# A change to a kernel

A Trainium2 kernel in raw Bass. Each change is traced through the code before it is run; then its result is given, and at the end why.

## The inputs

The reference program's inputs, by name, type and shape:

~~~text
x: float32 [2, 1024, 256]
ctx_1024: float32 [2, 77, 256]
g_xattn: float32 [2]
g_ffn: float32 [2]
L0_xattn_W: float32 [256, 256]
L0_xattn_b: float32 [256]
L0_ffn_ln1_g: float32 [256]
L0_ffn_ln1_b: float32 [256]
L0_ffn_w1: float32 [1024, 256]
L0_ffn_b1: float32 [1024]
L0_ffn_ln2_g: float32 [1024]
L0_ffn_ln2_b: float32 [1024]
L0_ffn_w2: float32 [256, 1024]
L0_ffn_b2: float32 [256]
L1_xattn_Wk1: float32 [256, 256]
L1_xattn_Wq1: float32 [256, 256]
L1_xattn_Wv1: float32 [256, 256]
L1_xattn_Wk2: float32 [256, 256]
L1_xattn_Wq2: float32 [256, 256]
L1_xattn_Wv2: float32 [256, 256]
L1_xattn_W1: float32 [256, 256]
L1_xattn_b1: float32 [256]
L1_xattn_W2: float32 [256, 256]
L1_xattn_b2: float32 [256]
L1_xattn_gamma: float32 [256]
L1_xattn_beta: float32 [256]
L1_ffn_Wg: float32 [256, 8]
L1_ffn_bg: float32 [8]
L1_ffn_W1: float32 [8, 256, 1024]
L1_ffn_b1: float32 [8, 1024]
L1_ffn_W2: float32 [8, 1024, 256]
L1_ffn_b2: float32 [8, 256]
~~~

## The kernel

This version passes the check below. Parts that the changes do not touch are left out, as marked.

~~~python
from contextlib import ExitStack
import concourse.bass as bass
from concourse import mybir
F32 = mybir.dt.float32
BF16 = mybir.dt.bfloat16
I32 = mybir.dt.int32
U32 = mybir.dt.uint32
ALU = mybir.AluOpType
ACT = mybir.ActivationFunctionType
X = mybir.AxisListType.X
P = 128
MAGIC = 1.5 * 2.0 ** 23
# ... lines 13 to 15 left out
def gated_blocks_kernel(
    nc: bass.Bass, x, ctx_in, g_xattn, g_ffn,
# ... lines 18 to 20 left out
):
    B, S, D = x.shape
    C = ctx_in.shape[1]
    H = w1.shape[0]
    E = Wg.shape[1]
    DC, HC = D // P, H // P
# ... lines 27 to 32 left out
    K = 2
    SLOTS = B * S * K
    TILES = (SLOTS + E * (P - 1)) // P
    U = 3
    TURN = 2 * U
    assert D == 256 and S == 1024 and H == 1024 and TILES % U == 0 and TB == GB * G
    EW = 2 * DC * H + 2 * HC * D
# ... lines 40 to 47 left out
    with ExitStack() as stack:
        def sem(name):
            return stack.enter_context(nc.semaphore(name))
        def keep(name, shape, dt=F32):
            return stack.enter_context(nc.sbuf_tensor(name, shape, dt))
        ps = stack.enter_context(nc.psum_tensor("ps", [P, 8, 512], F32))
        def bank(k):
            return ps[:, k, :]
        def bank16(k):
            return ps[:, k, :].bitcast(BF16)
# ... lines 58 to 68 left out
        expert_b1 = keep("expert_b1", [P, E * HC])
# ... lines 70 to 76 left out
        def expert_w2(e, part):
            base = 2 * DC * H + part * HC * D
            return EWS[:, e, base:base + HC * D].rearrange("p (m d) -> p m d", m=HC)
        def block_parts(e, k):
            if k < EBLK // 2:
                return expert_w1(e, 0)[:, k, :], expert_w1(e, 1)[:, k, :]
            m = (k - EBLK // 2) * (HC // 2)
            return tuple(expert_w2(e, part)[:, m:m + HC // 2, :].rearrange("p m d -> p (m d)")
# ... lines 85 to 96 left out
        def sb3(name, shape, dt=F32):
            return early3.enter_context(nc.sbuf_tensor(name, shape, dt))
# ... lines 99 to 108 left out
        def sb12(name, shape, dt=F32):
            return st12.enter_context(nc.sbuf_tensor(name, shape, dt))
        T1 = sb12("T1", [P, DC, H], BF16)
        T2 = sb12("T2", [P, HC, D], BF16)
# ... lines 113 to 125 left out
        bias_rows = bias_rows[0:E * HC + DC, :]
# ... lines 127 to 129 left out
        w1_s = borrowed[:, 0:2 * HC * D].bitcast(F32).rearrange("p (c d) -> p c d", c=HC)
        t1_s = borrowed[:, 2 * HC * D:3 * HC * D].rearrange("p (c d) -> p c d", c=HC)
        t2_s = borrowed[:, 3 * HC * D:4 * HC * D].rearrange("p (c d) -> p c d", c=DC)
        w2_s = stage_in[:]
        s1 = ExitStack()
        def sb1(name, shape, dt=F32):
            return s1.enter_context(nc.sbuf_tensor(name, shape, dt))
# ... lines 137 to 156 left out
        def sb2(name, shape, dt=F32):
            return s2.enter_context(nc.sbuf_tensor(name, shape, dt))
        q2 = sb2("q2", [P, 2, H], BF16)
        q2T = sb2("q2T", [P, 2, HC, P], BF16)
# ... lines 161 to 183 left out
        def sb3o(name, shape, dt=F32):
            return s3.enter_context(nc.sbuf_tensor(name, shape, dt))
# ... lines 186 to 189 left out
        rowsum = sb3o("rowsum", [P, TB])
        rowinv = sb3o("rowinv", [P, TB])
        top3 = sb3o("top3", [P, GB, G])
        total3 = sb3o("total3", [P, GB, G])
        p2T = sb3o("p2T", [C, GB, G * P])
        s3.close()
        early3.close()
        s5 = ExitStack()
        def sb5(name, shape, dt=F32):
            return s5.enter_context(nc.sbuf_tensor(name, shape, dt))
        NTK = NT * K
        weight = sb5("weight", [P, NT, K])
        src_row = sb5("src_row", [P, TILES], I32)
        dst_row = sb5("dst_row", [P, TILES], I32)
        tile_expert = sb5("tile_expert", [P, TILES], I32)
        pe_exp = sb5("pe_exp", [P, NT, E])
        gsum = sb5("gsum", [P, NT])
        gtop = sb5("gtop", [P, NT, 8])
        gidx = sb5("gidx", [P, NT, 8], U32)
        gidx_f = sb5("gidx_f", [P, NT, K])
        onehot = sb5("onehot", [P, NT, K, E])
        count = sb5("count", [P, NT, E])
        tiles_upto = sb5("tiles_upto", [P, 2, NT, E])
        denom = sb5("denom", [P, NT])
        combine = sb5("combine", [P, NT, E])
        combineT = sb5("combineT", [E, NT, P])
        strictly_lower = sb5("strictly_lower", [P, P])
        ones5 = sb5("ones5", [P, P])
        iota_e = sb5("iota_e", [P, E])
        iota_p = sb5("iota_p", [P, P])
        iota_j = sb5("iota_j", [P, TILES])
        code_in = sb5("code_in", [P, NT, K])
        code_tile = sb5("code_tile", [P, NT, K])
        etiles = sb5("etiles", [P, E])
        eend = sb5("eend", [P, 2, E])
        prefix = sb5("prefix", [P, NT, E])
        place = sb5("place", [P, NT, K])
        picked = sb5("picked", [P, NT, K, E])
# ... lines 228 to 234 stand in the diff
        dst_f = sb5("dst_f", [P, TILES])
        ended = sb5("ended", [P, TILES, E])
        tile_expert_f = sb5("tile_expert_f", [P, TILES])
        src_now = sb5("src_now", [P, U], I32)
        dst_now = sb5("dst_now", [P, U], I32)
        rows_in = sb5("rows_in", [P, U, 2 * D], BF16)
        xT = sb5("xT", [P, U, 2, DC, P], BF16)
        hid = sb5("hid", [P, 2, HC * P])
        hot_lo = hid[:, 0, :].bitcast(BF16).rearrange("p (u k n) -> p u k n", u=2, k=8)
        hid16 = sb5("hid16", [P, 2, 2, HC, P], BF16)
        rows_out = sb5("rows_out", [P, U, D])
        s5.close()
        both = EWS[:, 0, :].bitcast(F32).rearrange("p (g j k d) -> p g j k d", g=2, j=G, k=K)
        stage_done, waited_alone = sem("stage_done"), sem("waited_alone")
        in_x = [sem(f"in_x{g}") for g in range(NG)]
        in_first, in_w12, in_w, in_gates = sem("in_first"), sem("in_w12"), sem("in_w"), sem("in_gates")
        in_vec, in_vec2, in_late = sem("in_vec"), sem("in_vec2"), sem("in_late")
        block_in = [sem("block_in0"), sem("block_in1")]
        block_high, block_split = sem("block_high"), sem("block_split")
        const_made, gates_made = sem("const_made"), sem("gates_made")
        su_psum, su_copied, su_abs, su_scale, su_rounded, su_tern = (sem(n) for n in (
            "su_psum", "su_copied", "su_abs", "su_scale", "su_rounded", "su_tern"))
        a_moments, a_rstd, a_h, a_hT = (sem(n) for n in ("a_moments", "a_rstd", "a_h", "a_hT"))
        a_shifted, a_probs, a_pT, a_total, a_relu, a_centred = (sem(n) for n in (
            "a_shifted", "a_probs", "a_pT", "a_total", "a_relu", "a_centred"))
        a_rounded, a_q, a_qT, a_b2 = (sem(n) for n in ("a_rounded", "a_q", "a_qT", "a_b2"))
        f_diag, f_hidden, f_gelu, f_mean, f_sq, f_rstd = (sem(n) for n in (
            "f_diag", "f_hidden", "f_gelu", "f_mean", "f_sq", "f_rstd"))
        f_scaled, f_q, f_qT_psum, f_qT, f_y = (sem(n) for n in (
            "f_scaled", "f_q", "f_qT_psum", "f_qT", "f_y"))
        c_moments, c_rstd, c_n, c_nT_psum, c_nT = (sem(n) for n in (
            "c_moments", "c_rstd", "c_n", "c_nT_psum", "c_nT"))
        c_qm_psum, c_qm, c_vp_psum, c_vp = (sem(n) for n in ("c_qm_psum", "c_qm", "c_vp_psum", "c_vp"))
        c_scores, c_max, c_exp, c_pT_psum, c_pT, c_att, c_acc = (sem(n) for n in (
            "c_scores", "c_max", "c_exp", "c_pT_psum", "c_pT", "c_att", "c_acc"))
        d_moments = [sem(f"d_moments{g}") for g in range(GB)]
        d_rstd = [sem(f"d_rstd{g}") for g in range(GB)]
        d_shift, d_exp, d_pT, d_norm2, d_nT, d_bias = (sem(n) for n in (
            "d_shift", "d_exp", "d_pT", "d_norm2", "d_nT", "d_bias"))
        d_pre, d_hT, d_norm3, d_relu, d_n4, d_hi, d_lo, d_n4T, d_stored = (sem(n) for n in (
            "d_pre", "d_hT", "d_norm3", "d_relu", "d_n4", "d_hi", "d_lo", "d_n4T", "d_stored"))
        r_const, r_exp, r_count, r_prefix, r_hot, r_hot_used, r_code, r_rows, r_expert = (
            sem(n) for n in ("r_const", "r_exp", "r_count", "r_prefix", "r_hot", "r_hot_used",
                             "r_code", "r_rows", "r_expert"))
        r_shift, r_combine, r_cT_psum, r_cT, r_b2, r_b2_in = (sem(n) for n in (
            "r_shift", "r_combine", "r_cT_psum", "r_cT", "r_b2", "r_b2_in"))
# ... lines 281 to 288 stand in the diff
            eng.wait_ge(s, n)
            eng.sem_inc(waited_alone, 1)
        def stage_end(eng, n):
            eng.drain().then_inc(stage_done, 1)
            wait_alone(eng, stage_done, 5 * n)
        END_1, END_2, END_3, END_5 = 1, 2, 3, 4
        class Ring:
            def __init__(self, name, first, size, steps, groups):
                self.first, self.size, self.steps, self.groups = first, size, steps, groups
                self.full = [sem(f"{name}_full{k}") for k in range(size)]
                self.read = [sem(f"{name}_read{k}") for k in range(size)]
            def use(self, turn, g, what, half=0):
                use = turn * self.groups * sum(size for _, size in self.steps)
                for name, size in self.steps:
                    if name == what:
                        return use + g * size + half
                    use += self.groups * size
            def bank(self, *which):
                return bank(self.first + self.use(*which) % self.size)
            def wait(self, eng, *which):
                n = self.use(*which)
                eng.wait_ge(self.full[n % self.size], n // self.size + 1)
            def free(self, *which):
                return self.read[self.use(*which) % self.size]
            def fill(self, eng, *which):
                n = self.use(*which)
                if n >= self.size:
                    eng.wait_ge(self.read[n % self.size], n // self.size)
                return self.bank(*which), self.full[n % self.size]
        a_ring = Ring("a_ring", 0, 6, (("hT", 2), ("scores", 1), ("pT", 1), ("att", 2), ("qT", 1)), NG)
        d_ring = Ring("d_ring", 5, 3, (("pT", 1), ("att", 2), ("nT", 2), ("pre", 2), ("ff", 2), ("n4T", 2),
                                       ("logits", 1)), GB)
        def cols(ap, n):
            return ap.unsqueeze(len(ap.shape)).to_broadcast(list(ap.shape) + [n])
        def rows4(ap):
            return ap.unsqueeze(1).to_broadcast([P, G, ap.shape[-1]])
        B2_BANKS = (4, 6, 0, 4)
        LATE = (E - 1 - EARLY) * EBLK
        SU_TRANSPOSED = {1: "W", 5: "Wq1", 6: "Wk1", 7: "Wq2", 8: "Wv1"}
        block = stack.enter_context(nc.Block())
        @block.sync
        def _(sp):
            def vec(dst, src, s):
                sp.dma_start(dst, src.partition_broadcast(P)).then_inc(s, 16)
            def mat(dst, src, s):
                sp.dma_start(dst, src.rearrange("(c p) n -> p c n", p=P)).then_inc(s, 16)
# ... lines 335 to 351 left out
            sp.dma_start(bias_rows[0:E * HC, :], e1b.rearrange("e (m p) -> (e m) p", p=P)).then_inc(in_w, 16)
            sp.dma_start(bias_rows[E * HC:E * HC + DC, :], f1b.rearrange("(c p) -> c p", p=P)).then_inc(in_w, 16)
# ... lines 354 to 356 left out
            for dst, src in ((F1_s, F1), (F2_s, F2), (Wg_s, Wg)):
                mat(dst[:], src, in_late)
            sp.dma_start(e2b_s[:], e2b).then_inc(in_late, 16)
            for dst, src in ((f2b_s, f2b), (gamma_s, gamma), (beta_s, beta), (bg_s, bg)):
                vec(dst[:], src, in_late)
            def load_block(n, e, k):
# ... lines 363 to 365 left out
                else:
                    f0 = (k - EBLK // 2) * (HC // 2) * P
                    sp.dma_start(stage_in[:, s, :].rearrange("p (m d) -> p m d", m=HC // 2),
                                 E2[e, f0:f0 + HC // 2 * P, :].rearrange("(m p) d -> p m d", p=P)
# ... lines 370 to 421 left out
        def _(pool):
# ... lines 423 to 437 left out
            def rsqrt(dst, var, a, c, half, done):
                pool.tensor_scalar(dst, var, a, c, ALU.mult, ALU.add)
                pool.drain()
                pool.tensor_tensor(dst, dst, half, ALU.pow).then_inc(done, 1)
            def split_block(n, e, k):
                hi, lo = block_parts(e, k)
                pool.wait_ge(block_high, EBLK * n + k + 1)
                pool.tensor_tensor(lo, stage_in[:, k % 2, :], hi, ALU.subtract).then_inc(block_split, 1)
# ... lines 446 to 458 left out
            for n, w_s in enumerate((w1_s, w2_s)):
# ... lines 460 to 489 left out
            def split_late(first, end):
                for at in range(first, end):
# ... lines 492 to 538 left out
            pool.iota(iota_j[:], pattern=[[1, TILES]], base=0, channel_multiplier=0,
# ... lines 540 to 552 left out
            def gather(j, u):
                wait_alone(pool, m_src, j + 1)
                pool.indirect_dma_start(
                    out=rows_in[:, u, :], out_offset=None, in_=split_rows,
                    in_offset=bass.IndirectOffsetOnAxis(ap=src_now[:, u:u + 1], axis=0)).then_inc(m_rows[u], 16)
            def scatter(j, u, before):
                wait_alone(pool, m_y, j + 1)
                if before is not None:
                    wait_alone(pool, m_out[(u - 1) % U], before)
                pool.indirect_dma_start(
                    out=choice_rows, out_offset=bass.IndirectOffsetOnAxis(ap=dst_now[:, u:u + 1], axis=0),
                    in_=rows_out[:, u, :], in_offset=None).then_inc(m_out[u], 16)
            for u in range(U):
                gather(u, u)
            gather(U, 0)
            scatter(0, 0, None)
            with pool.Fori(0, TILES // U - 2) as i:
                for k in range(1, U + 1):
                    gather(U * (i + 1) + k, k % U)
                    scatter(U * i + k, k % U, 16 * (i + 1))
            for j in range(TILES - 2 * U + 1, TILES):
                if j + U < TILES:
                    gather(j + U, j % U)
                scatter(j, j % U, 16 * ((j - 1) // U + 1))
            for u in range(U):
                pool.wait_ge(m_out[u], 16 * (TILES // U))
            stage_end(pool, END_5)
        @block.scalar
        def _(act):
            def high_block(n, e, k):
                act.wait_ge(block_in[k % 2], 16 * ((EBLK // 2) * n + k // 2 + 1))
                act.activation(block_parts(e, k)[0], stage_in[:, k % 2, :], ACT.Copy).then_inc(block_high, 1)
            su_to = {
                0: lambda at: (act.activation(ctxT.rearrange("p c b k -> p (c b k)"), at[:, 0:DC * B * C], ACT.Copy),),
                3: lambda at: (act.activation(tqT[:].rearrange("p b c k -> p (b c k)"), at[:, 0:DC * B * C], ACT.Copy),),
                4: lambda at: (act.activation(w_sum, at[:, 0:2], ACT.Copy),),
                9: lambda at: (act.activation(expert_b1[:], at[:, 0:E * HC], ACT.Copy),
                               act.activation(f1b_s[:], at[:, E * HC:E * HC + DC], ACT.Copy)),
                10: lambda at: (act.activation(K2T.rearrange("p c k -> p (c k)"), at[:, 0:DC * B * C], ACT.Copy),),
                11: lambda at: (act.activation(V2[:].rearrange("p b d -> p (b d)"), at[0:C, :], ACT.Copy),),
                12: lambda at: (act.activation(M1[:].rearrange("p c d -> p (c d)"), at, ACT.Copy),),
                13: lambda at: (act.activation(A2.rearrange("p c k -> p (c k)"), at[:, 0:DC * B * C], ACT.Copy,
                                               scale=float(C) ** -0.5),),
            }
            def su_copy(n):
# ... lines 598 to 601 left out
                elif n in SU_TRANSPOSED:
                    act.activation(raw[SU_TRANSPOSED[n] + "T"].rearrange("p c d -> p (c d)"), at, ACT.Copy)
                elif n == 14:
                    for b in range(B):
                        act.activation(WVA[:, b, :, D:DV], at[:, 0:DC * B * C].rearrange(
                            "p (c b k) -> p c b k", c=DC, b=B)[:, :, b, :], ACT.Copy)
                        act.activation(WVA[:, b, :, 0:D], raw["Wv1"], ACT.Copy)
                elif n < 17:
                    act.activation(T1[:, n - 15, :], bank16(6 + n % 2), ACT.Copy)
                else:
                    m = 4 * (n - 17)
                    act.activation(T2[:, m:m + 4, :].rearrange("p m d -> p (m d)"), bank16(6 + n % 2), ACT.Copy)
                act.drain().then_inc(su_copied, 1)
            def a_copy(g, what, dst, n, done):
                for c in range(n):
                    a_ring.wait(act, 0, g, what, c)
                    src = a_ring.bank(0, g, what, c)[0:dst(c).shape[0], :]
                    act.activation(dst(c), src.bitcast(BF16) if what == "qT" else src, ACT.Copy
# ... lines 620 to 656 left out
            for n, (w_s, t_s) in enumerate(((w1_s, t1_s), (w2_s, t2_s))):
                act.wait_ge(su_rounded, n + 1)
                act.activation(t_s.rearrange("p a b -> p (a b)"), w_s.rearrange("p a b -> p (a b)"), ACT.Sign,
                               bias=minus_magic[:]).then_inc(su_tern, 1)
# ... lines 661 to 665 left out
            def gelu(t, u):
                act.wait_ge(f_hidden, t + 1)
                act.activation(y2[:, u, :], ps[:, 2 * u:2 * u + 2, :].rearrange("p a n -> p (a n)"),
                               ACT.Gelu, scale=act_scale[:, u:u + 1],
                               accum_out=ysum[:, u:u + 1]).then_inc(f_gelu, 1)
            def square(t, u):
                act.wait_ge(f_mean, t + 1)
                act.activation(square_out[:, u, :], y2[:, u, :], ACT.Square, bias=neg_mean[:, u:u + 1],
                               accum_out=ysq[:, u:u + 1]).then_inc(f_sq, 1)
            def stage2_tile(t, u, ahead, e, k):
# ... lines 676 to 678 left out
                act.activation(q2T[:, u, :, :].rearrange("p m n -> p (m n)"), bank16(4 + u),
                               ACT.Copy).then_inc(f_qT, 1)
# ... lines 681 to 696 left out
            def c_copy_nT(b, g):
                act.wait_ge(c_nT_psum, GB * b + g + 1)
                for c in range(DC):
                    last = act.activation(nT[:, c, g * 512:(g + 1) * 512], bank(DC * g + c), ACT.Copy)
                last.then_inc(c_nT, 1)
            def c_copy_qm(b, k):
                o, g = k % DC, k // DC
                act.wait_ge(c_qm_psum, DC * GB * b + k + 1)
                act.activation(QmT[:, o, g * 512:(g + 1) * 512], bank((4 + k) % 5), ACT.Copy,
                               scale=float(S) ** -0.5).then_inc(c_qm, 1)
            def c_copy_vp(b, i):
                act.wait_ge(c_vp_psum, TB * b + i + 1)
                act.activation(VP[:, i, :], bank((8 + i) % 5)[:, 0:DV], ACT.Copy).then_inc(c_vp, 1)
            def c_tile(b, i):
# ... lines 711 to 714 left out
                act.activation(Pr[:, 0:L], ps[:, 0:2, :].rearrange("p a n -> p (a n)")[:, 0:L], ACT.Exp,
                               bias=negmax[:, i:i + 1], accum_out=rowsum[:, i:i + 1]).then_inc(c_exp, 1)
                act.wait_ge(c_pT_psum, TB * b + i + 1)
                act.activation(PT[:, 0:L], ps[:, 2:4, :].rearrange("p a n -> p (a n)")[:, 0:L],
                               ACT.Copy).then_inc(c_pT, 1)
# ... lines 720 to 722 left out
            def d_copy(b, g, what, dst, n, done, **how):
                for c in range(n):
                    d_ring.wait(act, b, g, what, c)
                    src = d_ring.bank(b, g, what, c)
                    bias = {"bias": how["bias"][:, c:c + 1]} if how else {}
                    act.activation(dst(c), src[0:dst(c).shape[0], :], ACT.Identity if how else ACT.Copy, **bias
# ... lines 729 to 734 left out
            def d_copy_pre(b, g):
                if b:
                    act.wait_ge(d_stored, 16 * GB * b)
                d_copy(b, g, "pre", lambda c: preT[:, g, c, :], DC, d_pre, bias=f1b_s)
# ... lines 739 to 743 left out
            def d_high(b, g):
                act.wait_ge(d_n4, GB * b + g + 1)
                act.activation(split3[:, g, :, 0:D], acc[:, b, g, :, :], ACT.Copy).then_inc(d_hi, 1)
# ... lines 747 to 766 left out
                    c_tile(b, i)
                    if y < 0:
                        continue
                    if i < 2:
                        d_copy_nT(y, i)
                    elif i == 2:
                        d_copy_pre(y, 0)
                    elif i == 3:
                        d_copy_pre(y, 1)
                    elif i == 5:
                        d_relu_norm3(y, 0)
                    elif i == 6:
                        d_relu_norm3(y, 1)
                    elif i == 7:
                        d_high(y, 0)
                        d_high(y, 1)
                if y >= 0:
                    d_copy_n4T(y, 0)
                    d_copy_n4T(y, 1)
            def high_late(first, end):
                for at in range(first, end):
                    n = EARLY + at // EBLK
                    high_block(n, ORDER[n], at % EBLK)
            for part in (d_exponential, d_copy_pT, d_copy_nT, d_copy_pre, d_relu_norm3, d_high, d_copy_n4T):
                if part == d_copy_nT:
                    act.wait_ge(c_acc, TB * B)
                    high_late(0, 6)
                elif part == d_relu_norm3:
                    high_late(6, LATE)
                for g in range(GB):
                    part(B - 1, g)
            stage_end(act, END_3)
            act.wait_ge(r_shift, 1)
            act.activation(pe_exp[:], pe_exp[:], ACT.Exp).then_inc(r_exp, 1)
            act.wait_ge(r_cT_psum, 1)
            for n in range(NT // 4):
                last = act.activation(combineT[:, 4 * n:4 * n + 4, :].rearrange("e t p -> e (t p)"),
                                      ps[0:E, 4 + n, :], ACT.Copy)
# ... lines 805 to 817 stand in the diff
            with act.Fori(0, TILES // TURN) as i:
                for q in range(TURN):
                    hidden(TURN * i + q, q % 2, expert_of(TURN * i + q))
            for j in range(TILES // TURN * TURN, TILES):
                hidden(j, j % 2, expert_of(j))
            stage_end(act, END_5)
        @block.vector
        def _(dve):
            def group_moments(tile_of, k, done):
                for j in range(G):
                    dve.bn_stats(stats[:, j, :], tile_of(j))
                dve.drain()
                for j in range(G):
                    dve.bn_aggr(moments[:, k, j, :], stats[:, j, :])
                dve.drain().then_inc(done, 1)
            def normalise(out_of, tile_of, k):
                for j in range(G):
                    dve.tensor_scalar(out_of(j), tile_of(j), moments[:, k, j, 0:1], rstd[:, k, j:j + 1],
                                      ALU.subtract, ALU.mult)
                dve.drain()
            def res_tile(g):
                return lambda j: res[:, G * g + j, :]
            for g in range(NG):
                dve.wait_ge(in_x[g], 16)
                group_moments(res_tile(g), g, a_moments)
            for g in range(NG):
                dve.wait_ge(a_rstd, g + 1)
                normalise(lambda j: h1[:, g, j, :], res_tile(g), g)
                dve.drain().then_inc(a_h, 1)
                if g == 0:
                    dve.wait_ge(su_psum, 3)
                    dve.tensor_tensor(tq[:], bank(6)[0:C, :].rearrange("p (b d) -> p b d", b=B),
                                      Wb_s[0:C, :].unsqueeze(1).to_broadcast([C, B, D]), ALU.add)
                    dve.drain().then_inc(su_copied, 1)
            for g in range(NG):
                a_ring.wait(dve, 0, g, "scores")
                sc = a_ring.bank(0, g, "scores")[:, 0:G * C].rearrange("p (j k) -> p j k", j=G)
                dve.tensor_reduce(top[:, g, :], sc, X, ALU.max)
                dve.drain()
                dve.tensor_tensor(probs[:, g, :, :], sc, cols(top[:, g, :], C), ALU.subtract)
# ... lines 858 to 872 left out
            for g in range(NG):
# ... lines 874 to 878 left out
                for j in range(G):
                    last = dve.scalar_tensor_tensor(h1[:, g, j, :], res[:, G * g + j, :],
                                                    moments[:, g, j, 0:1], ln1_g_s[:], ALU.subtract, ALU.mult)
                last.then_inc(a_centred, 1)
            for g in range(NG):
                dve.wait_ge(a_rstd, NG + g + 1)
                u, at = h1[:, g, :, :], slice(G * g, G * (g + 1))
# ... lines 886 to 906 left out
            def make_diag(t, u):
                dve.tensor_scalar(diag[:, u, :], ident[:], inverse1[:, bass.ds(t, 1)], None, ALU.mult)
                dve.tensor_copy(act_scale[:, u:u + 1], scale1[:, bass.ds(t, 1)])
                dve.drain().then_inc(f_diag, 1)
            def finish(t, u):
                dve.wait_ge(f_y, t + 1)
                r = res[:, bass.ds(t, 1), :].rearrange("p o d -> p (o d)")
# ... lines 914 to 979 left out
            def c_tile(b, i):
                L = (i + 1) * P
                dve.wait_ge(c_scores, TB * b + i + 1)
                dve.tensor_reduce(negmax[:, i:i + 1], ps[:, 0:2, :].rearrange("p a n -> p (a n)")[:, 0:L],
# ... lines 984 to 986 left out
            def d_shift_scores(b, g):
# ... lines 988 to 990 left out
                dve.tensor_tensor(s2raw[:, b, g, :, :], s2raw[:, b, g, :, :], cols(top3[:, g, :], C),
                                  ALU.subtract).then_inc(d_shift, 1)
            def norm_start(b, g):
                group_moments(lambda j: acc[:, b, g, j, :], GB + g, d_moments[g])
                for j in range(G):
                    a = acc[:, b, g, j, :]
                    dve.scalar_tensor_tensor(a, a, moments[:, GB + g, j, 0:1], gamma_s[:],
                                             ALU.subtract, ALU.mult)
# ... lines 999 to 1004 left out
            def halves(b, g, what):
# ... lines 1006 to 1008 left out
            def d_attended(b, g):
# ... lines 1010 to 1014 left out
                for h, at, read in halves(b, g, "att"):
# ... lines 1016 to 1032 left out
            def d_fed_forward(b, g):
                dve.wait_ge(d_bias, GB * b + g + 1)
                for h, at, read in halves(b, g, "ff"):
# ... lines 1036 to 1052 left out
            def d_low(b, g):
                dve.wait_ge(d_hi, GB * b + g + 1)
                dve.tensor_tensor(split3[:, g, :, D:2 * D], acc[:, b, g, :, :], split3[:, g, :, 0:D],
                                  ALU.subtract).then_inc(d_lo, 1)
# ... lines 1057 to 1114 left out
            dve.tensor_tensor(pe_exp[:], logits[:], cols(gsum[:], E), ALU.subtract).then_inc(r_shift, 1)
# ... lines 1116 to 1166 left out
            dve.tensor_tensor(ended[:], cols(iota_j[:], E), ends.unsqueeze(1).to_broadcast([P, TILES, E]),
                              ALU.is_ge)
            dve.tensor_tensor(etiles[:], ends, etiles[:], ALU.subtract)
            dve.drain()
            dve.tensor_reduce(tile_expert_f[:], ended[:], X, ALU.add)
            dve.tensor_tensor(prefix[:], upto, count_total(ps, NT, E), ALU.subtract)
# ... lines 1173 to 1181 left out
            dve.drain()
            dve.tensor_reduce(place[:], picked[:], X, ALU.add)
            dve.drain()
            dve.tensor_scalar(place_hi[:], place[:], 1.0 / P, -0.5 + 0.5 / P, ALU.mult, ALU.add)
            dve.drain()
            dve.tensor_scalar(place_hi[:], place_hi[:], MAGIC, -MAGIC, ALU.add, ALU.add)
            dve.drain()
            dve.scalar_tensor_tensor(place_lo[:], place_hi[:], -float(P), place[:], ALU.mult, ALU.add)
            hi_flat = place_hi[:].rearrange("p t k -> p (t k)")
            dve.tensor_tensor(hot_hi[:], iota_j[:].unsqueeze(1).to_broadcast([P, NTK, TILES]),
                              cols(hi_flat, TILES), ALU.is_equal)
            dve.drain()
            for a, part in enumerate((code_in, code_tile)):
                dve.tensor_tensor(coded[:, :, a, :], hot_hi[:], cols(part[:].rearrange("p t k -> p (t k)"), TILES),
                                  ALU.mult)
            lo_flat = place_lo[:].rearrange("p t k -> p (t k)")
            for q in range(NTK // 8):
                if q >= 2:
                    dve.wait_ge(r_hot_used, q - 1)
                dve.tensor_tensor(hot_lo[:, q % 2, :, :], iota_p[:].unsqueeze(1).to_broadcast([P, 8, P]),
                                  cols(lo_flat[:, 8 * q:8 * q + 8], P), ALU.is_equal).then_inc(r_hot, 1)
            dve.wait_ge(r_code, 1)
            dve.tensor_copy(code[:], bank(2)[:, 0:TILES])
            dve.drain()
            dve.tensor_tensor(code[:], bank(2)[:, TILES:2 * TILES], code[:], ALU.add)
            dve.drain()
            dve.tensor_scalar(dst_f[:], code[:], 0.0, pad_row[:, 0:1], ALU.is_equal, ALU.mult)
            dve.tensor_scalar(src_f[:], code[:], 0.5, -0.75, ALU.mult, ALU.add)
            dve.drain()
            dve.tensor_tensor(dst_f[:], dst_f[:], code[:], ALU.add)
            dve.tensor_scalar(src_f[:], src_f[:], MAGIC, -MAGIC, ALU.add, ALU.add)
            dve.drain()
            dve.tensor_scalar(dst_row[:], dst_f[:], -1.0, None, ALU.add)
            dve.tensor_scalar(src_row[:], src_f[:], 0.0, None, ALU.max)
            dve.drain()
            def take_xT(j):
                dve.wait_ge(m_xT_psum, j[0] + 1)
                dve.tensor_copy(xT[:, j[1] % U, :, :, :].rearrange("p a c n -> p (a c n)"),
# ... lines 1220 to 1240 stand in the diff
                dve.wait_ge(r_b2, n + 1)
                for h in range(2):
                    t = 4 * n + 2 * h
                    r = res[:, t:t + 2, :].rearrange("p j d -> p (j d)")
                    last = dve.tensor_tensor(r, bank(B2_BANKS[n] + h), r, ALU.add)
# ... lines 1246 to 1271 stand in the diff
                dve.wait_ge(z_in[g % 2], 16 * (g // 2 + 1))
                for k in range(K):
                    for j in range(G):
                        t = G * g + j
                        dve.scalar_tensor_tensor(res[:, t, :], both[:, g % 2, j, k, :], weight[:, t, k:k + 1],
                                                 res[:, t, :], ALU.mult, ALU.add)
                    dve.drain()
                dve.drain().then_inc(z_sum, 1)
        @block.tensor
        def _(pe):
            def product(dst, lhsT, rhs, n=DC):
                for c in range(n):
                    last = pe.matmul(dst, lhsT(c), rhs(c), start=(c == 0), stop=(c == n - 1))
                return last
            def transpose_group(bank_of, tile_of):
                for j in range(G):
                    for c in range(DC):
                        last = pe.transpose(bank(bank_of(c))[:, j * P:(j + 1) * P],
                                            tile_of(j)[:, c * P:(c + 1) * P], ident[:])
                return last
            def su_step(n):
                at = bank(6 + n % 2)
                if n == 2:
                    pe.wait_ge(su_copied, 2)
                elif n == 14:
                    pe.wait_ge(su_copied, 14)
                elif n > 2:
                    pe.wait_ge(su_copied, 3 if n == 3 else n - 1)
                if n == 0:
                    for c in range(DC):
                        for b in range(B):
                            k = (c * B + b) * C
                            last = pe.transpose(at[:, k:k + C], ctx_s[:, b, c * P:(c + 1) * P], ident[0:C, 0:C])
                elif n in SU_TRANSPOSED:
                    for c in range(DC):
                        for c2 in range(DC):
                            last = pe.transpose(at[:, c2 * D + c * P:c2 * D + (c + 1) * P],
                                                raw[SU_TRANSPOSED[n]][:, c, c2 * P:(c2 + 1) * P], ident[:])
# ... lines 1310 to 1321 left out
                elif n == 9:
                    last = pe.transpose(at[:, 0:E * HC + DC], bias_rows, ident[0:E * HC + DC, 0:E * HC + DC])
# ... lines 1324 to 1344 left out
                elif n < 17:
                    c = n - 15
                    pe.wait_ge(su_tern, 1)
                    for m in range(HC):
# ... lines 1349 to 1421 left out
            def transposes(t, u):
                pe.wait_ge(f_q, t + 1)
                for m in range(HC):
                    last = pe.transpose(bank16(4 + u)[:, m * P:(m + 1) * P], q2[:, u, m * P:(m + 1) * P], ident16[:])
                last.then_inc(f_qT_psum, 1)
            def second_layer(t, u):
                pe.wait_ge(f_qT, t + 1)
                for m in range(HC):
                    last = pe.matmul(bank(6 + u)[:, 0:D], q2T[:, u, m, :], T2[:, m, :],
                                     start=(m == 0), stop=(m == HC - 1))
# ... lines 1432 to 1577 left out
            stage_end(pe, END_3)
            pe.wait_ge(r_const, 1)
            pe.wait_ge(r_count, 1)
            flat_count = count[:].rearrange("p t e -> p (t e)")
            pe.matmul(bank(0)[:, 0:NT * E], strictly_lower[:], flat_count, start=True, stop=True)
            pe.matmul(bank(1)[:, 0:NT * E], ones5[:], flat_count, start=True, stop=True).then_inc(r_prefix, 1)
            pe.wait_ge(r_combine, 1)
            for t in range(NT):
                last = pe.transpose(ps[0:E, 4 + t // 4, (t % 4) * P:(t % 4 + 1) * P], combine[:, t, :], ident[:])
            last.then_inc(r_cT_psum, 1)
            pe.wait_ge(r_cT, 1)
            def second_biases(n):
                for j in range(4):
                    last = pe.matmul(bank(B2_BANKS[n] + j // 2)[:, (j % 2) * D:(j % 2 + 1) * D],
                                     combineT[:, 4 * n + j, :], e2b_s[:], start=True, stop=True)
                last.then_inc(r_b2, 1)
            second_biases(0)
            second_biases(1)
            for q in range(NTK // 8):
                pe.wait_ge(r_hot, q + 1)
                for k in range(8):
                    n = 8 * q + k
                    last = pe.matmul(bank(2)[:, 0:2 * TILES], hot_lo[:, q % 2, k, :],
                                     coded[:, n, :, :].rearrange("p a j -> p (a j)"),
                                     start=(n == 0), stop=(n == NTK - 1))
                last.then_inc(r_hot_used, 1)
                if q == NTK // 8 - 1:
                    pe.drain().then_inc(r_code, 1)
            second_biases(2)
            pe.wait_ge(r_b2_in, 1)
            second_biases(3)
            def tile_in(j, turn):
                u = j[1] % U
                pe.wait_ge(m_rows[u], 16 * (turn + 1))
                for n in range(2 * DC):
                    last = pe.transpose(bank16(6 * (j[1] % 2))[:, n * P:(n + 1) * P],
                                        rows_in[:, u, n * P:(n + 1) * P], ident16[:])
                last.then_inc(m_xT_psum, 1)
# ... lines 1616 to 1637 stand in the diff
                if turn is not None:
                    tile_in((j0 + 2, q + 2), turn)
                first_product((j0 + 1, q + 1), e_next)
                second_product((j0, q), e_now)
                return e_next
            pe.wait_ge(r_expert, 1)
            pe.wait_ge(r_b2_in, 4)
            pe.wait_ge(block_split, E * EBLK)
            tile_in((0, 0), 0)
            tile_in((1, 1), 0)
            first_product((0, 0), expert_of((0, 0)))
            with pe.Fori(0, TILES // TURN) as i:
                e = expert_of((TURN * i, 0))
                for q in range(TURN):
                    e = step(TURN * i + q, q, 2 * i + (q + 2) // U, e)
            rest = TILES // TURN * TURN
            e = expert_of((rest, rest))
            for j in range(rest, TILES - 1):
                e = step(j, j, (j + 2) // U if j + 2 < TILES else None, e)
            second_product((TILES - 1, TILES - 1), e)
            stage_end(pe, END_5)
def count_total(ps, NT, E):
    return ps[:, 1, 0:NT * E].rearrange("p (t e) -> p t e", t=NT)
def q1T_flat(q1T, t, c, j, G, P, DC):
    flat = q1T[:].rearrange("p g c n -> p (g c n)")
    return flat[:, bass.ds((t - j) * (DC * P) + c * G * P + j * P, P)]
def expert_w1_at(EWS, e, part, DC, H):
    mine = EWS[:, bass.ds(e, 1), :].rearrange("p o n -> p (o n)")
    return lambda c, m: mine[:, part * DC * H + c * H + m * P:part * DC * H + c * H + (m + 1) * P]
def expert_w2_at(EWS, e, part, DC, H, HC, D):
    mine = EWS[:, bass.ds(e, 1), :].rearrange("p o n -> p (o n)")
    first = 2 * DC * H + part * HC * D
    return lambda m: mine[:, first + m * D:first + (m + 1) * D]
_INS = ['x', 'ctx_1024', 'g_xattn', 'g_ffn', 'L0_xattn_W', 'L0_xattn_b', 'L0_ffn_ln1_g', 'L0_ffn_ln1_b',
        'L0_ffn_w1', 'L0_ffn_b1', 'L0_ffn_ln2_g', 'L0_ffn_ln2_b', 'L0_ffn_w2', 'L0_ffn_b2',
        'L1_xattn_Wk1', 'L1_xattn_Wq1', 'L1_xattn_Wv1', 'L1_xattn_Wk2', 'L1_xattn_Wq2', 'L1_xattn_Wv2',
        'L1_xattn_W1', 'L1_xattn_b1', 'L1_xattn_W2', 'L1_xattn_b2', 'L1_xattn_gamma', 'L1_xattn_beta',
        'L1_ffn_Wg', 'L1_ffn_bg', 'L1_ffn_W1', 'L1_ffn_b1', 'L1_ffn_W2', 'L1_ffn_b2']
_OUTS = [((2, 1024, 256), 'float32')]
def kernel(**inputs):
# ... lines 1678 to 1687 left out
    for i, (shape, dtype) in enumerate(_OUTS):
# ... lines 1689 to 1694 left out
~~~

## The check

Each version is built for the chip and then run in the instruction-level simulator with its race detector on. The run must end, and the outputs must be finite and agree with the reference within bounds. A version can fail by a data race, a semaphore race, a deadlock, NaN or inf, wrong values, a read of memory that it has not written, or a refusal by the build. The simulator fills memory that was never written with NaN and refuses most reads of bytes that still belong to an earlier tile.

## Change 1, to the kernel above

~~~diff
--- before.py
+++ after.py
@@ -228,7 +228,9 @@
         place_hi = sb5("place_hi", [P, NT, K])
         place_lo = sb5("place_lo", [P, NT, K])
         hot_hi = sb5("hot_hi", [P, NTK, TILES], BF16)
-        coded = sb5("coded", [P, NTK, 2, TILES], BF16)
+        shared = sb5("shared", [P, NTK * TILES])
+        coded = shared[:].bitcast(BF16).rearrange("p (n a j) -> p n a j", n=NTK, a=2)
+        with_low = shared[:, 0:HC * P].rearrange("p (m n) -> p m n", m=HC)
         code = sb5("code", [P, TILES])
         pad_row = sb5("pad_row", [P, 1])
         src_f = sb5("src_f", [P, TILES])
@@ -281,8 +283,8 @@
         m_rows = [sem(f"m_rows{u}") for u in range(U)]
         m_out = [sem(f"m_out{u}") for u in range(U)]
         m_src = sem("m_src")
-        m_xT_psum, m_xT, m_hid_psum, m_hid, m_hid16, m_y_psum, m_y = (sem(n) for n in (
-            "m_xT_psum", "m_xT", "m_hid_psum", "m_hid", "m_hid16", "m_y_psum", "m_y"))
+        m_xT_psum, m_xT, m_hid_psum, m_low, m_joined, m_hid, m_hid16, m_y_psum, m_y = (sem(n) for n in (
+            "m_xT_psum", "m_xT", "m_hid_psum", "m_low", "m_joined", "m_hid", "m_hid16", "m_y_psum", "m_y"))
         z_in = [sem("z_in0"), sem("z_in1")]
         z_sum, z_out = sem("z_sum"), sem("z_out")
         def wait_alone(eng, s, n):
@@ -805,13 +807,20 @@
             last.then_inc(r_cT, 1)
             for k in range(EBLK):
                 high_block(E - 1, ORDER[E - 1], k)
+            def first_parts(half):
+                return ps[:, 2 + 2 * half:4 + 2 * half, :].rearrange("p b (m a n) -> p (b m) a n", m=2, a=2)
             def hidden(j, v, e):
-                act.wait_ge(m_hid_psum, j + 1)
-                for m in range(HC):
-                    last = act.activation(hid[:, v, m * P:(m + 1) * P],
-                                          bank(2 + 2 * v + m // 4)[:, (m % 4) * P:(m % 4 + 1) * P],
-                                          ACT.Gelu_apprx_tanh, bias=expert_b1[:, bass.ds(e * HC + m, 1)])
-                last.then_inc(m_hid, 1)
+                for half in range(2):
+                    act.wait_ge(m_hid_psum, 2 * j + half + 1)
+                    act.activation(with_low[:, half * HC // 2:(half + 1) * HC // 2, :], first_parts(half)[:, :, 1, :],
+                                   ACT.Copy).then_inc(m_low, 1)
+                for half in range(2):
+                    act.wait_ge(m_joined, 2 * j + half + 1)
+                    for m in range(half * HC // 2, (half + 1) * HC // 2):
+                        at = hid[:, v, m * P:(m + 1) * P]
+                        last = act.activation(at, at, ACT.Gelu_apprx_tanh,
+                                              bias=expert_b1[:, bass.ds(e * HC + m, 1)])
+                    last.then_inc(m_hid, 1)
             def expert_of(j):
                 return act.value_load(tile_expert[0:1, bass.ds(j, 1)], min_val=0, max_val=E - 1)
             act.wait_ge(r_expert, 1)
@@ -1220,21 +1229,29 @@
                                 bank16(6 * (j[1] % 2))[:, 0:4 * P]).then_inc(m_xT, 1)
             def name_rows(j):
                 dve.tensor_copy(src_now[:, j[1] % U:j[1] % U + 1], src_row[:, bass.ds(j[0], 1)]).then_inc(m_src, 1)
-            def split_hidden(j):
+            def hidden_rows(j):
                 v = j[1] % 2
-                dve.wait_ge(m_hid, j[0] + 1)
-                hi = hid16[:, v, 0, :, :].rearrange("p m n -> p (m n)")
-                lo = hid16[:, v, 1, :, :].rearrange("p m n -> p (m n)")
-                dve.tensor_copy(hi, hid[:, v, :])
-                dve.drain()
-                dve.tensor_tensor(lo, hid[:, v, :], hi, ALU.subtract).then_inc(m_hid16, 1)
+                halves = [slice(half * HC // 2 * P, (half + 1) * HC // 2 * P) for half in range(2)]
+                for half, at in enumerate(halves):
+                    dve.wait_ge(m_low, 2 * j[0] + half + 1)
+                    first = ps[:, 2 + 2 * half:4 + 2 * half, :].rearrange("p b (m a n) -> p (b m) a n", m=2, a=2)
+                    dve.tensor_tensor(hid[:, v, at].rearrange("p (m n) -> p m n", m=HC // 2),
+                                      first[:, :, 0, :], with_low[:, half * HC // 2:(half + 1) * HC // 2, :],
+                                      ALU.add).then_inc(m_joined, 1)
+                for half, at in enumerate(halves):
+                    hi = hid16[:, v, 0, :, :].rearrange("p m n -> p (m n)")[:, at]
+                    lo = hid16[:, v, 1, :, :].rearrange("p m n -> p (m n)")[:, at]
+                    dve.wait_ge(m_hid, 2 * j[0] + half + 1)
+                    dve.tensor_copy(hi, hid[:, v, at])
+                    dve.drain()
+                    dve.tensor_tensor(lo, hid[:, v, at], hi, ALU.subtract).then_inc(m_hid16, 1)
             def take_y(j, stored):
                 u = j[1] % U
                 dve.wait_ge(m_y_psum, j[0] + 1)
                 if stored is not None:
                     dve.wait_ge(m_out[u], 16 * stored)
                 dve.tensor_copy(dst_now[:, u:u + 1], dst_row[:, bass.ds(j[0], 1)])
-                dve.tensor_copy(rows_out[:, u, :], bank(1)[:, 0:D]).then_inc(m_y, 1)
+                dve.tensor_copy(rows_out[:, u, :], bank(1 + 6 * (j[1] % 2))[:, 0:D]).then_inc(m_y, 1)
             for j in range(U):
                 name_rows((j, j))
             for n in range(NT // 4):
@@ -1246,26 +1263,28 @@
                 last.then_inc(r_b2_in, 1)
             take_xT((0, 0))
             take_xT((1, 1))
+            hidden_rows((0, 0))
             for j in range(TURN):
+                take_xT((j + 2, j + 2))
                 if j:
                     take_y((j - 1, j - 1), (j - 1) // U or None)
-                take_xT((j + 2, j + 2))
                 name_rows((j + U, j + U))
-                split_hidden((j, j))
+                hidden_rows((j + 1, j + 1))
             with dve.Fori(1, TILES // TURN - 1) as i:
                 for q in range(TURN):
                     j = TURN * i + q
+                    take_xT((j + 2, q + 2))
                     take_y((j - 1, q + TURN - 1), 2 * i + (q - 1) // U)
-                    take_xT((j + 2, q + 2))
                     name_rows((j + U, q + U))
-                    split_hidden((j, q))
+                    hidden_rows((j + 1, q + 1))
             for j in range((TILES // TURN - 1) * TURN, TILES):
-                take_y((j - 1, j - 1), (j - 1) // U)
                 if j + 2 < TILES:
                     take_xT((j + 2, j + 2))
+                take_y((j - 1, j - 1), (j - 1) // U)
                 if j + U < TILES:
                     name_rows((j + U, j + U))
-                split_hidden((j, j))
+                if j + 1 < TILES:
+                    hidden_rows((j + 1, j + 1))
             take_y((TILES - 1, TILES - 1), (TILES - 1) // U)
             stage_end(dve, END_5)
             for g in range(NT // G):
@@ -1616,22 +1635,28 @@
             def expert_of(j):
                 return pe.value_load(tile_expert[0:1, bass.ds(j[0], 1)], min_val=0, max_val=E - 1)
             def first_product(j, e):
-                u, v = j[1] % U, j[1] % 2
+                u = j[1] % U
                 pe.wait_ge(m_xT, j[0] + 1)
                 hi, lo = expert_w1_at(EWS, e, 0, DC, H), expert_w1_at(EWS, e, 1, DC, H)
-                for m in range(HC):
-                    dst = bank(2 + 2 * v + m // 4)[:, (m % 4) * P:(m % 4 + 1) * P]
-                    terms = [(w(c, m), xT[:, u, a, c, :]) for c in range(DC) for w, a in ((hi, 0), (hi, 1), (lo, 0))]
-                    for n, (lhsT, rhs) in enumerate(terms):
-                        last = pe.matmul(dst, lhsT, rhs, start=(n == 0), stop=(n == len(terms) - 1))
-                last.then_inc(m_hid_psum, 1)
+                for half in range(2):
+                    if j[1]:
+                        pe.wait_ge(m_joined, 2 * j[0] + half - 1)
+                    for m in range(half * HC // 2, (half + 1) * HC // 2):
+                        at = bank(2 + m // 2)[:, (m % 2) * 2 * P:(m % 2 + 1) * 2 * P]
+                        for c in range(DC):
+                            pe.matmul(at, hi(c, m), xT[:, u, :, c, :], start=(c == 0), stop=False)
+                            last = pe.matmul(at[:, 0:P], lo(c, m), xT[:, u, 0, c, :], start=False,
+                                             stop=(c == DC - 1))
+                    last.then_inc(m_hid_psum, 1)
             def second_product(j, e):
                 v = j[1] % 2
-                pe.wait_ge(m_hid16, j[0] + 1)
                 hi, lo = expert_w2_at(EWS, e, 0, DC, H, HC, D), expert_w2_at(EWS, e, 1, DC, H, HC, D)
-                terms = [(hid16[:, v, a, m, :], w(m)) for m in range(HC) for a, w in ((0, hi), (0, lo), (1, hi))]
-                for n, (lhsT, rhs) in enumerate(terms):
-                    last = pe.matmul(bank(1)[:, 0:D], lhsT, rhs, start=(n == 0), stop=(n == len(terms) - 1))
+                for half in range(2):
+                    pe.wait_ge(m_hid16, 2 * j[0] + half + 1)
+                    for m in range(half * HC // 2, (half + 1) * HC // 2):
+                        for n, (a, w) in enumerate(((0, hi), (1, hi), (0, lo))):
+                            last = pe.matmul(bank(1 + 6 * v)[:, 0:D], hid16[:, v, a, m, :], w(m),
+                                             start=(m == 0 and n == 0), stop=(m == HC - 1 and n == 2))
                 last.then_inc(m_y_psum, 1)
             def step(j0, q, turn, e_now):
                 e_next = expert_of((j0 + 1, q + 1))
~~~

### Trace

1. Hunks in order.
 - `coded` becomes a bf16 view of new `shared` [P, NTK*TILES] fp32, and `with_low` views its first HC*P floats.
 - New semaphores `m_low` and `m_joined`.
 - ACT `hidden`: per half, copies the second column group of PSUM to `with_low`, then applies Gelu in place on `hid`. `m_hid` counts two per tile.
 - DVE `hidden_rows`: joins PSUM and `with_low` into `hid`, then splits to `hid16`. `take_y` reads bank 1 or 7.
 - DVE loop: `take_xT` comes before `take_y`, and `hidden_rows` runs one tile ahead.
 - PE `first_product`: banks 2–5, 256-column matmuls, a wait on `m_joined`. `second_product`: bank 1+6v, half waits.

2. Sizes. SLOTS = 4096 and HC = 8. The code names E without its number. E*HC+DC must fit 128 partitions, and E = 8 gives TILES = 5112//128 = 39, divisible by 3. NTK = 32, so `shared` is 1248 floats = 4992 bytes, and the old `coded` was 32*2*39*2 = 4992 bytes. There is no growth, and 1024 floats fit in 1248. The bf16 view has 2496 = 32*2*39 elements.

3. Does `with_low` overwrite `coded` while PE still reads it? ACT first writes it after `act.wait_ge(m_hid_psum, 2 * j + half + 1)`. That increment comes from a matmul issued after every `coded` matmul, and the Trainium skill's TensorE page states that matmuls start and complete in program order. Closed. `hot_lo` on `hid[:, 0]` is closed by `dve.wait_ge(r_code, 1)`, which stands before the first join on DVE.

4. Arithmetic of `first_product`. For m = 0 the region is bank 2, columns 0:256; m = 1 takes 256:512; m = 2 starts bank 3; m = 7 ends bank 5. The moving operand `xT[:, u, :, c, :]` is [P, 2, 128], 256 columns, equal in count to the output. Columns 0:128 collect hi·x0 + lo·x0, columns 128:256 collect hi·x1. Their sum holds the same three terms as the removed list. The view `(m a n)` with m=2, a=2 gives n=128; stride 256 continues across b at 512, so `(b m)` merges.

5. Do the start flags lose a partial sum? `start=(c == 0)` clears bits for the whole bank. At m = 1 it clears those of m = 0, but m = 0 has already received all four matmuls, and the data stays. Inside one m: c=0 hi overwrites 256 columns and sets bits, lo adds to 128, c=1 hi adds to 256, lo adds. Correct. Columns 128:256 never see `stop=True`; the Trainium skill's PSUM page says that flag has no observable effect and that a synchronised partial read is allowed. Whether the builder or simulator objects is not shown.

6. Operands. The ACT copy reads PSUM and writes fp32 SBUF. The DVE join has one PSUM input and one SBUF input, within the one-PSUM-input rule. Gelu in place is elementwise. `half * HC // 2` gives 0, 4, 8, so slices are 0:512 and 512:1024.

7. Reuse of banks 2–5. Tile 1 half 0 waits `2 * j[0] + half - 1` = 1, the join of tile 0 half 0; half 1 waits 2. Tile 20: 39 and 40, joins of tile 19. Tile 38: 75 and 76. Each join itself waited `m_low`, so the ACT read is finished too. While PE writes banks 4,5 of a tile, ACT and DVE are on 2,3. ACT and DVE on one bank pair are ordered by `m_low`. The guard `if j[1]` is false only for (0, 0), since steps pass q + 1. For tile 0, the banks' earlier uses end before `pe.wait_ge(r_b2_in, 4)`, which follows DVE's `code` reads of bank 2.

8. Reuse of `with_low` and `hid`. ACT writes tile j half 0 after `hidden(j - 1)` has waited `m_joined` 2(j-1)+2, so DVE has read both halves. DVE writes `hid[:, v]` of tile j; tile j-2's Gelu was waited for through `m_hid` in `hidden_rows(j - 2)`, and DVE's own reads are earlier, with the drains of `hidden_rows(j - 1)` between. Gelu reads `hid` after `m_joined`; the split reads after `m_hid` 2j+half+1. hi reaches the subtraction through a drain.

9. Question: with `hidden_rows` one tile ahead, does DVE overwrite `hid16[:, v]` that PE still reads? Trip j runs `take_y(j - 1)` and later `hidden_rows(j + 1)`. `take_y` waits `m_y_psum` ≥ j, so `second_product(j - 1)`, the earlier user of that v, is complete. At j = 0 there is no `take_y`, but v = 1 is new.

10. Bank 1 or 7. `second_product(j)` overwrites y of tile j-2. It waits `m_hid16` ≥ 2j+1, raised by `hidden_rows(j)`, which follows `take_y(j - 2)` on DVE, with drains between. Parity: in the loop `take_y` gets q+5, the same parity as tile j-1, since TURN is even. Bank 7 held second biases (banks 6,7); `r_b2_in` 4 covers that read. Transposes use banks 0 and 6, disjoint.

11. `take_xT(j + 2)` now precedes `take_y(j - 1)`. Slot (j+2)%3 held tile j-1. It waits `m_xT_psum` ≥ j+3, the `tile_in(j + 2)` of step j, and `first_product(j - 1)` ran in step j-2, so PE order closes it. `tile_in(j + 2)` reuses the bank of tile j; `first_product(j)` already waited `m_xT` ≥ j+1.

12. Deadlock. DVE: xT 0, xT 1, rows 0 (needs `first_product(0)` only). j=0: `take_xT(2)` needs `tile_in(2)`, which needs gather 2, already named. `hidden_rows(1)` needs `first_product(1)`, with joins 1,2 already given. j=1: `take_xT(3)` needs step 1, after `second_product(0)`, with `m_hid16` = 2 present, and gather 3 named at j=0. Generally gather j+2 stands on the pool just before scatter j-1 and after scatter j-2, whose `take_y` was in the previous trip. So the swap adds no cycle. j=36 takes xT 38; j=37 does `hidden_rows(38)`; j=38 does only `take_y(37)`, then `take_y(38)`. ACT supplies 78 of `m_low`, matching DVE.

13. Source rows: `name_rows(j + U)` follows `take_xT(j + 2)`, so `tile_in(j)` is long complete and `rows_in` and `src_now` slot j%3 are free. The `m_out` targets in `take_y` are unchanged: `2 * i + (q - 1) // U` is (j-1)//3.

14. Weighing: no printed line leaves an access unordered or a count off. The riskiest new access is PE rewriting banks 2–5, single-buffered, under ACT and DVE reads; `pe.wait_ge(m_joined, 2 * j[0] + half - 1)` closes it. The remaining doubt is the builder's view of the unstopped columns and the three-dimensional moving operand. The forecast is a pass.

Verdict before the run: it passes the check (chance of passing: 86 in 100).

### Result

The version passed the check.

## Why change 1 passed

A near version failed with a data race:

~~~text
PsumBankConflict: PSUM bank conflict (core 0): PE WRITE(ps) and the earlier DVE READ(ps) both use PSUM bank 1, partitions 0-31, and nothing orders them: the earlier instruction is DVE instruction #881 and engine PE is only synchronized with DVE instructions through #876.
Prior Instruction I-3281 : DVE TensorCopy out=[dt.float32@rows_out_set:[[768, 128], [1, 256]]] in=[dt.float32@ps_set+512:[[4096, 128], [1, 256]]]  update:S[m_y]++1
[cut]
~~~

From that version to this one:

~~~diff
--- before.py
+++ after.py
@@ -1252,5 +1252,5 @@
                     dve.wait_ge(m_out[u], 16 * stored)
                 dve.tensor_copy(dst_now[:, u:u + 1], dst_row[:, bass.ds(j[0], 1)])
-                dve.tensor_copy(rows_out[:, u, :], bank(1)[:, 0:D]).then_inc(m_y, 1)
+                dve.tensor_copy(rows_out[:, u, :], bank(1 + 6 * (j[1] % 2))[:, 0:D]).then_inc(m_y, 1)
             for j in range(U):
                 name_rows((j, j))
@@ -1656,5 +1656,5 @@
                     for m in range(half * HC // 2, (half + 1) * HC // 2):
                         for n, (a, w) in enumerate(((0, hi), (1, hi), (0, lo))):
-                            last = pe.matmul(bank(1)[:, 0:D], hid16[:, v, a, m, :], w(m),
+                            last = pe.matmul(bank(1 + 6 * v)[:, 0:D], hid16[:, v, a, m, :], w(m),
                                              start=(m == 0 and n == 0), stop=(m == HC - 1 and n == 2))
                 last.then_inc(m_y_psum, 1)
~~~

The place where the near version breaks is the y bank. DVE now runs `hidden_rows((j + 1, j + 1))` a trip early, so trip j-1 raises the `m_hid16` values for tile j before `take_y` of tile j-1, which comes in trip j. `second_product(j)` waits only on `m_hid16`, so PE may start tile j's product while y of tile j-1 is still unread.

This version is safe because `bank(1 + 6 * v)` and `bank(1 + 6 * (j[1] % 2))` alternate banks 1 and 7. Tile j overwrites y of tile j-2, whose `take_y` stands before `hidden_rows(j)` in trip j-1, with a drain before the increment.

The near version kept `bank(1)` in both lines. Its message names the pair: a PE write to `ps` and the earlier DVE TensorCopy into `rows_out` from `ps_set+512`, bank 1, updating `m_y`. PE was synchronised only through DVE #876, and the read is #881.

In the kernel before the change, bank 1 was single too, but `take_y` of tile j-1 preceded `split_hidden((j, j))`, whose `m_hid16` PE awaited.

The deciding rule, in the message and on the Trainium skill's PSUM page, is that two engines must not use one bank and quadrant unordered. The near version on a chip: not run.

The trace in hindsight. Step 10 decided it: `second_product(j)` meets y of tile j-2, and `hidden_rows(j)` follows that `take_y` on DVE. 

Step 14 ranked banks 2–5 as the riskiest access; the near run shows the y bank to be a place that fails once it is single. Step 2's 39 tiles rest on E = 8.

The pass settles, for build and simulator only, the doubts about the columns 128:256 that never see `stop=True` and about the three-dimensional moving operand.

To carry over. When a consumer's work is moved a trip ahead of the read that frees a PSUM bank, check whether the semaphore the writer waits on still comes after that read; if not, either the writer must also wait for that read, or the bank needs a second copy and the wait must cover the read two tiles back.
